# A change to a kernel

A Trainium2 kernel in raw Bass. Each change is traced through the code before it is run; then its result is given, and at the end why.

## The inputs

From the reference program:

~~~python
kernel_name = 'mk_prb_d1_jaxref_r4_dbcecd'
_drawn_inputs = setup_inputs
def setup_inputs(seed: int=0):
    np.random.seed(seed)
    _w = jnp.asarray
    def _L0_attn_setup():
        import jax, jax.numpy as jnp
        import numpy as np
        B, L, D_IN, D_OUT, H, WIN = (1, 512, 256, 256, 16, 64)
        D_H = D_OUT // H
        key = jax.random.key(seed)
        ks = jax.random.split(key, 5)
        s = 0.02
        return {'x': jax.random.normal(ks[0], (B, L, D_IN), dtype=jnp.float32), 'Wq': jax.random.normal(ks[1], (D_IN, D_OUT), dtype=jnp.float32) * s, 'Wk': jax.random.normal(ks[2], (D_IN, D_OUT), dtype=jnp.float32) * s, 'Wv': jax.random.normal(ks[3], (D_IN, D_OUT), dtype=jnp.float32) * s, 'Wo': jax.random.normal(ks[4], (D_OUT, D_IN), dtype=jnp.float32) * s}
    _L0_attn_in = _L0_attn_setup()
    def _L0_ffn_setup():
        import jax, jax.numpy as jnp
        import numpy as np
        EPS = 1e-06
        LN_EPS = 1e-05
        def _absmean_core(W):
            gamma = jnp.mean(jnp.abs(W)) + EPS
            Ws = W / gamma
            Wq = jnp.sign(Ws) * jnp.minimum(jnp.round(jnp.abs(Ws)), 1.0)
            return (Wq, gamma)
        @jax.custom_vjp
        def absmean(W):
            return _absmean_core(W)[0]
        def _absmean_fwd(W):
            Wq, gamma = _absmean_core(W)
            return (Wq, gamma)
        def _absmean_bwd(gamma, g):
            return (g / gamma,)
        absmean.defvjp(_absmean_fwd, _absmean_bwd)
        def layernorm(x, w, b, eps=LN_EPS):
            mu = jnp.mean(x, axis=-1, keepdims=True)
            var = jnp.mean((x - mu) ** 2, axis=-1, keepdims=True)
            return (x - mu) * jax.lax.rsqrt(var + eps) * w + b
        key = jax.random.key(seed)
        k1, k2, k3 = jax.random.split(key, 3)
        d, h = (256, 1024)
        B, T = (8, 512)
        return {'x': jax.random.normal(k1, (B, T, d), jnp.float32), 'W_fc': jax.random.normal(k2, (h, d), jnp.float32), 'ln_w': jnp.ones((h,), jnp.float32), 'ln_b': jnp.zeros((h,), jnp.float32), 'W_proj': jax.random.normal(k3, (d, h), jnp.float32)}
    _L0_ffn_in = _L0_ffn_setup()
    _d = {'L0_attn_x': _L0_attn_in['x'], 'L0_attn_Wq': _L0_attn_in['Wq'], 'L0_attn_Wk': _L0_attn_in['Wk'], 'L0_attn_Wv': _L0_attn_in['Wv'], 'L0_attn_Wo': _L0_attn_in['Wo'], 'L0_ffn_W_fc': _L0_ffn_in['W_fc'], 'L0_ffn_ln_w': _L0_ffn_in['ln_w'], 'L0_ffn_ln_b': _L0_ffn_in['ln_b'], 'L0_ffn_W_proj': _L0_ffn_in['W_proj']}
    _x0 = _d['L0_attn_x']
    _d['L0_attn_x'] = jax.random.normal(jax.random.fold_in(jax.random.key(seed), 1), (8, 512, 256), dtype=_x0.dtype)
    del _x0
    return _d
def setup_inputs(seed=0):
    import zlib
    import numpy as np
    out = dict(_drawn_inputs(seed))
    spreads = {'L0_ffn_ln_w': (1.0, 0.2), 'L0_ffn_ln_b': (0.0, 0.1)}
    factors = {'L0_attn_Wq': 8.0, 'L0_attn_Wk': 8.0, 'L0_attn_Wv': 8.0, 'L0_attn_Wo': 8.0}
    for name, (base, spread) in spreads.items():
        noise = np.random.default_rng([zlib.crc32(name.encode()), seed]).standard_normal(out[name].shape)
        drawn = base * np.exp(spread * noise) if base else spread * noise
        out[name] = jnp.asarray(drawn.astype(out[name].dtype))
    for name, factor in factors.items():
        out[name] = (out[name] * factor).astype(out[name].dtype)
    return out
~~~

## The kernel

This version passes the check below. Parts that the changes do not touch are left out, as marked.

~~~python
import concourse.bass as bass
from concourse import mybir
from contextlib import ExitStack
def attention_and_ternary_ffn(
    nc: bass.Bass,
    x: bass.AP,
    w_q: bass.AP,
    w_k: bass.AP,
    w_v: bass.AP,
    w_o: bass.AP,
    w_fc: bass.AP,
    ln_w: bass.AP,
# ... lines 13 to 15 left out
):
# ... lines 17 to 23 left out
    P = 128
    NB, L, D = x.shape
    HID = w_fc.shape[1]
    H = 16
    DH = D // H
    W = 64
    NT = L // P
    KD = D // P
    NH = HID // P
    NF = NH // 2
    NJ = L // W
    NP = H // 2
    HALF = NJ // 2
    VC = 2 * DH + 1
# ... lines 38 to 42 left out
    with ctx:
        def sb(name, shape, dt):
# ... lines 45 to 51 stand in the diff
        proj_t = sb("proj_t", [P, NH, D], fp16)
        lnw = sb("lnw", [P, NH], fp32)
        lnb = sb("lnb", [P, NH], fp32)
        lnw_s = sb("lnw_s", [P, NH], fp32)
# ... lines 56 to 63 left out
        attn_scale = sb("attn_scale", [P, 1], fp32)
        crow = sb("crow", [1, 2 * D], fp32)
        csum = sb("csum", [P, 2, D], fp32)
        ident = sb("ident", [P, P], fp32)
        ones = sb("ones", [P, P], fp32)
# ... lines 69 to 72 left out
        bn6 = sb("bn6", [P, NT, 6], fp32)
        mv = sb("mv", [P, NT, 2], fp32)
        veps = sb("veps", [P, NT], fp32)
        rstd = sb("rstd", [P, NT], fp32)
        xn = sb("xn", [P, NT, D], fp32)
        res = sb("res", [P, NT, D], fp32)
        xt_hi = sb("xt_hi", [P, KD, L], fp16)
        xt_lo = sb("xt_lo", [P, KD, L], fp16)
        qk_split = sb("qk_split", [P, 2, KD, 2, L], fp16)
# ... lines 82 to 85 left out
        gel = sb("gel", [P, NT, HID], fp32)
# ... lines 87 to 89 left out
        g_hi = sb("g_hi", [P, NH, L], fp16)
        g_lo = sb("g_lo", [P, NH, L], fp16)
        negmax = sb("negmax", [P, NJ, NP], fp32)
        mt = sb("mt", [4 * NP, 2, 2, P], bf16)
        shift = sb("shift", [P, NJ, NP * P], bf16)
        PB = 3
# ... lines 96 to 99 left out
        proj_t32 = flat[:, 0:2 * NH * D].bitcast(fp32).rearrange("p (k n) -> p k n", k=NH)
# ... lines 101 to 110 left out
        rs2 = sb("rs2", [P, NT], fp32)
        nrm2 = sb("nrm2", [P, NT], fp32)
        y_bufs = sb("y_bufs", [P, 3, NT, D], fp32)
        y_tmp, y_ffn, y_out = y_bufs[:, 0], y_bufs[:, 1], y_bufs[:, 2]
        proj_raw = y_bufs[:, 0:2].rearrange("p a t n -> p (a t) n")
        scratch = nc.dram_tensor("qk_scratch", [2, 2, D, L], fp16, kind="Internal").ap()
# ... lines 117 to 131 stand in the diff
        fc_done = event("fc_done", NF)
        sa_done = event("sa_done", NJ)
        mt_done = event("mt_done", 2)
        gt_done = event("gt_done", NF)
        proj_done = event("proj_done", NT)
        st_done = event("st_done", NJ)
        pv_done = event("pv_done", NJ)
        ct_done = event("ct_done", 2)
        wo_done = event("wo_done", NT)
        xt_hi_ready = event("xt_hi_ready", 1)
        qk_hi_ready = event("qk_hi_ready", 2)
        v_hi_ready = event("v_hi_ready", 1)
# ... lines 144 to 151 stand in the diff
        qk_ready = event("qk_ready", 2)
# ... lines 153 to 167 stand in the diff
        res_ready = event("res_ready", 1)
        rstd_ready = event("rstd_ready", 1)
        rstd2_ready = event("rstd2_ready", 1)
        p_lo_ready = event("p_lo_ready", NJ)
        w_loaded = sem("w_loaded")
        fc_loaded = sem("fc_loaded")
        ln_loaded = sem("ln_loaded")
        pool_const = sem("pool_const")
        consts_ready = sem("consts_ready")
# ... lines 177 to 185 stand in the diff
        scales_ready = sem("scales_ready")
        w_hi_ready = sem("w_hi_ready")
# ... lines 188 to 240 stand in the diff
                    sp.dma_start(scratch[s, part].rearrange("(k p) n -> p k n", p=P),
                                 qk_split[:, s, :, part]).then_inc(*sig(scratch_written[s]))
            def load_stack(b, s):
                wait(sp, b, scratch_written[s], 2)
                for half in range(2):
                    for a in range(2):
                        for c in range(2):
                            r = half * 4 * DH + (a * 2 + c) * DH
                            src = scratch[s, a if s == 0 else c].rearrange("(u d i) n -> u d i n", u=2, d=DH)[half]
                            if s == 0:
                                src = src.rearrange("d i (j q) -> d (i j) q", q=W)
                                dst = q_stack[r:r + DH].rearrange("p i j (u q) -> p (i j) u q", u=2)[:, :, half]
                            else:
                                dst = k_stack[r:r + DH, :, W:]
                            sp.dma_start(dst, src).then_inc(*sig(stacks_loaded))
            def shift_values(b):
                for part, ready in enumerate((v_hi_ready, v_ready)):
                    wait(sp, b, ready, 1)
                    sp.dma_start(v_odd[0:W, part, 1:NT], v_even[W:P, part, 0:NT - 1]).then_inc(*sig(v_shifted))
                    sp.dma_start(v_odd[W:P, part], v_even[0:W, part]).then_inc(*sig(v_shifted))
            def load_shift(b, h):
                wait(sp, b, mt_ready, h + 1)
                for c in range(2):
                    sp.dma_start(shift[W + c:W + c + 1, h * HALF:(h + 1) * HALF, :], mt[:, h, c, :]).then_inc(
                        *sig(shift_loaded[h]))
            def store(b, t):
                wait(sp, b, y_ready, t + 1)
                sp.dma_start(out[b, t * P:(t + 1) * P, :], y_out[:, t]).then_inc(*sig(stored))
            load_x(0)
            for i, w in enumerate((w_q, w_k, w_v, w_o)):
                sp.dma_start(w_raw[:, i], w.rearrange("(k p) n -> p k n", p=P)).then_inc(w_loaded, 16)
            sp.dma_start(lnw[:], ln_w).then_inc(ln_loaded, 16)
# ... lines 273 to 319 stand in the diff
            steps = [0]
            def step(ins):
# ... lines 322 to 324 left out
            def token_rstd(b):
                wait(pool, b, veps_ready, 1)
                g.tensor_tensor(rstd[:], veps[:], expo[:], ALU.pow).then_inc(*sig(rstd_ready))
            def hidden_rstd(b):
# ... lines 329 to 337 stand in the diff
                g.tensor_tensor(p_lo[:, j % PB], probs[:, j % PB], p_hi[:, j % PB], ALU.subtract).then_inc(
                    *sig(p_lo_ready))
# ... lines 340 to 345 left out
            g.affine_select(out=oh, in_=oh, compare_op=ALU.not_equal, fill=1.0, base=0,
                            pattern=[[0, 2], [1, W]], channel_multiplier=-1).then_inc(onehot_ready, 1)
# ... lines 348 to 360 left out
            for m in (mask_q[0:W].rearrange("p f u k -> p (f u) k"), mask_k[0:W]):
# ... lines 362 to 364 left out
                step(g.affine_select(out=m, in_=m, compare_op=ALU.is_ge, fill=NEG, base=W,
                                     pattern=[[0, n], [-1, P]], channel_multiplier=1))
            step(g.memset(mask_q[0:W, 1, :, 0:W], NEG))
            step(g.memset(mask_k[0:W, 1, 0:W], NEG))
            g.memset(mask_k[W:W + 2, :, :], 1.0).then_inc(consts_ready, 1)
# ... lines 370 to 407 stand in the diff
                s.activation(squares[:, t], gel[:, t], ACT.Square, accum_out=gsum[:, 1, t:t + 1]).then_inc(*sig(square_ready))
            def exp(b, j):
# ... lines 410 to 468 stand in the diff
            act.wait_ge(scales_ready, 1)
            for i in range(2):
                s.activation(w_hi[:, i], w_raw[:, i], ACT.Copy, scale=inv2[:, i:i + 1]).then_inc(w_hi_ready, 1)
            xt_upper(0)
            for i in range(2, 4):
                s.activation(w_hi[:, i], w_raw[:, i], ACT.Copy, scale=inv2[:, i:i + 1]).then_inc(w_hi_ready, 1)
            qk_upper(0, 0)
            qk_upper(0, 1)
# ... lines 477 to 488 stand in the diff
            pre = [0]
            def link_pre(ins):
                pre[0] += 1
                ins.then_inc(dve_pre, 1)
                dve.wait_ge(dve_pre, pre[0])
            def link(ins, b, name, n):
# ... lines 495 to 503 stand in the diff
                    last = v.bn_aggr(mv[:, t], bn6[:, t])
# ... lines 505 to 540 stand in the diff
                wait(dve, b, square_ready, NT)
                link(v.scalar_tensor_tensor(out=msq[:], in0=gsum[:, 0], scalar=-1.0 / (HID * HID), in1=gsum[:, 0],
                                            op0=ALU.mult, op1=ALU.mult), b, moment_step, 1)
                link(v.scalar_tensor_tensor(out=var2[:], in0=gsum[:, 1], scalar=1.0 / HID, in1=msq[:],
                                            op0=ALU.mult, op1=ALU.add), b, moment_step, 2)
                v.tensor_scalar(mean2[:], gsum[:, 0], -1.0 / HID, None, ALU.mult)
                v.tensor_scalar(var2[:], var2[:], 0.0, LN_EPS, ALU.max, ALU.add).then_inc(*sig(var_ready))
            def hidden_scales(b):
                wait(dve, b, rstd2_ready, 1)
                v.tensor_scalar(rs2[:], rstd2[:], pow2[:, 4:5], None, ALU.mult)
                link(v.tensor_tensor(nrm2[:], mean2[:], rstd2[:], ALU.mult), b, moment_step, 3)
            def add_projection(b, t):
# ... lines 553 to 566 stand in the diff
                    part = slice(a * W, (a + 1) * W)
                    last = v.tensor_tensor(ctxn[part, j], pv[part, :, a * DH:(a + 1) * DH],
                                           rden[part, j].unsqueeze(2).broadcast_to([W, NP, DH]), ALU.mult)
                last.then_inc(*sig(ctx_ready))
# ... lines 571 to 637 stand in the diff
                            apply_absolute_value=True)
            dve.wait_ge(ln_loaded, 32)
            v.tensor_reduce(red[:, 4:5], lnw[:], AX.X, ALU.max, apply_absolute_value=True).then_inc(red_ready, 1)
            normalize(0)
# ... lines 642 to 672 left out
            v.scalar_tensor_tensor(out=fc_t[:], in0=fc_raw, scalar=theta[:, 0:1], in1=bl,
                                   op0=ALU.is_gt, op1=ALU.subtract).then_inc(ternary_ready, 1)
            v_lower(0)
            dve.wait_ge(ternary_ready, 1)
            bl = below.rearrange("p (k n) -> p k n", k=NH)
            link_pre(v.tensor_scalar(bl, proj_raw, ntheta[:, 1:2], None, ALU.is_lt))
            v.scalar_tensor_tensor(out=proj_t32, in0=proj_raw, scalar=theta[:, 1:2], in1=bl,
# ... lines 680 to 694 stand in the diff
            PARTS = ((0, 0), (0, 1), (1, 0))
            xt = (xt_hi, xt_lo)
            wt = (w_hi, w_lo)
            gt = (g_hi, g_lo)
# ... lines 699 to 705 stand in the diff
                        for t in range(NT):
                            last = nc.tensor.transpose(ps[:, k, t * P:(t + 1) * P], xn[:, t, k * P:(k + 1) * P],
                                                       ident[:])
                    last.then_inc(*sig(xt_done))
# ... lines 710 to 715 stand in the diff
                            for pw, px in PARTS:
                                last = mm(ps[:, m], wt[pw][:, n, k, m * P:(m + 1) * P], xt[px][:, k],
                                          start=(i == 0), stop=(i == 3 * KD - 1))
# ... lines 719 to 724 stand in the diff
                            for px, pw in PARTS:
                                last = mm(ps[:, t // 2, (t % 2) * D:(t % 2 + 1) * D],
                                          xt[px][:, k, t * P:(t + 1) * P], wt[pw][:, 2, k],
                                          start=(i == 0), stop=(i == 3 * KD - 1))
# ... lines 729 to 734 stand in the diff
                            for px in range(2):
                                last = mm(ps[:, a], xt[px][:, k, n * P:(n + 1) * P], fc_t[:, k, a * L:(a + 1) * L],
                                          start=(i == 0), stop=(i == 2 * KD - 1))
                                i += 1
                    last.then_inc(*sig(fc_done))
# ... lines 740 to 755 left out
                elif kind == "st":
                    if n % HALF == 0:
                        wait(pe, b, shift_loaded[n // HALF], 2)
                    for a in range(2):
                        mm(ps[:, a], mask_k[:, 1 if n == 0 else 0], shift[:, n, a * 512:(a + 1) * 512],
                           start=True, stop=False)
                        for u in range(4):
                            i = a * 4 + u
                            last = mm(ps[:, a, u * P:(u + 1) * P], k_stack[:, i, n * W:n * W + P],
                                      q_stack[:, i, n], start=False, stop=(u == 3))
                    last.then_inc(*sig(st_done))
                elif kind == "gt":
                    wait(pe, b, gelu_ready, NT)
                    for a in range(2):
                        for t in range(NT):
                            last = nc.tensor.transpose(ps[:, a, t * P:(t + 1) * P],
                                                       gel[:, t, (2 * n + a) * P:(2 * n + a + 1) * P], ident[:])
                    last.then_inc(*sig(gt_done))
# ... lines 774 to 779 stand in the diff
                                      start=(i == 0 and pg == 0), stop=(i == NH - 1 and pg == 1))
                    last.then_inc(*sig(proj_done))
                elif kind == "pv":
# ... lines 783 to 786 left out
                    for i in range(NP):
                        for k, (pp, pw) in enumerate(PARTS):
                            last = mm(ps[:, i * VC:(i + 1) * VC], ps_hl[pp][:, n % PB, i], vals[:, pw, n // 2, i],
                                      start=(k == 0), stop=(k == 2))
                    last.then_inc(*sig(pv_done))
                elif kind == "ct":
                    wait(pe, b, ctx_ready, (n + 1) * HALF)
                    for i in range(HALF):
                        last = nc.tensor.transpose(ps[:, i * P:(i + 1) * P],
                                                   ctxn[:, n * HALF + i].rearrange("p u d -> p (u d)"), ident[:])
# ... lines 797 to 802 stand in the diff
                            last = mm(ps[:, 0:D], cts[pc][:, u, n * P:(n + 1) * P], wt[pw][:, 3, u],
# ... lines 804 to 838 stand in the diff
    import concourse.bacc as _bacc
# ... lines 840 to 865 left out
~~~

## The check

Each version is built for the chip and then run in the instruction-level simulator with its race detector on. The run must end, and the outputs must be finite and agree with the reference within bounds. A version can fail by a data race, a semaphore race, a deadlock, NaN or inf, wrong values, a read of memory that it has not written, or a refusal by the build. The simulator fills memory that was never written with NaN and refuses most reads of bytes that still belong to an earlier tile. The race detector takes semaphore waits and drains, with what follows from them, as order. Queue order serves between TensorE's matmuls and transposes, except in the row-tile case below; on another engine it does not order a compute instruction's write after an earlier compute instruction's read, whatever the distance. It also counts as data races, when nothing orders them, two engines on one PSUM bank and 32-partition quadrant, reads included; two matmuls from different row tiles of one tiling mode into one bank and quadrant; and two Pool instructions in which different Q7 cores both read or both write the same 16 partitions, the cores being counted from each operand's start partition. A wait on an engine's compute instruction covers its earlier compute instructions. Most reads of SBUF or PSUM bytes last written under another tensor's name are refused, padding included.

## Change 1, to the kernel above

~~~diff
--- before.py
+++ after.py
@@ -45,7 +45,7 @@
             return ctx.enter_context(nc.sbuf_tensor(name, shape, dt))
         def sem(name):
             return ctx.enter_context(nc.semaphore(name))
-        x_in = sb("x_in", [P, NT, D], fp32)
+        x_in = sb("x_in", [P, 2, NT, D], fp32)
         w_hi = sb("w_hi", [P, 4, KD, D], fp16)
         w_lo = sb("w_lo", [P, 4, KD, D], fp16)
         fc_t = sb("fc_t", [P, KD, HID], fp16)
@@ -117,15 +117,15 @@
         big = [ctx.enter_context(nc.psum_tensor(f"big{i}", [P, 2, 512], fp32)) for i in range(3)]
         small = [ctx.enter_context(nc.psum_tensor(f"small{i}", [P, 512], fp32)) for i in range(2)]
         PER = {}
-        def event(name, per, unit=1, ahead=0):
-            PER[name] = (sem(name), per * unit, unit, per * unit if ahead else 0)
+        def event(name, per, unit=1):
+            PER[name] = (sem(name), per, unit)
             return name
-        x_loaded = event("x_loaded", 1, 16)
+        x_loaded = [event(f"x_loaded{i}", 1, 16) for i in range(2)]
         scratch_written = [event(f"scratch_written{s}", 2, 16) for s in range(2)]
         stacks_loaded = event("stacks_loaded", 16, 16)
         v_shifted = event("v_shifted", 4, 16)
         shift_loaded = [event(f"shift_loaded{h}", 2, 16) for h in range(2)]
-        stored = event("stored", NT, 16, ahead=1)
+        stored = event("stored", NT, 16)
         xt_done = event("xt_done", 1)
         qk_done = event("qk_done", 2)
         v_done = event("v_done", 1)
@@ -144,8 +144,12 @@
         gelu_ready = event("gelu_ready", NF)
         square_ready = event("square_ready", NF)
         exp_ready = event("exp_ready", NJ)
-        p_hi_ready = event("p_hi_ready", NJ, ahead=1)
+        p_hi_ready = event("p_hi_ready", NJ)
         ct_hi_ready = event("ct_hi_ready", 2)
+        crow_done = event("crow_done", 1)
+        csum_done = event("csum_done", 1)
+        crow_copied = event("crow_copied", 1)
+        csum_copied = event("csum_copied", 1)
         xn_ready = event("xn_ready", 1)
         veps_ready = event("veps_ready", 1)
         xt_ready = event("xt_ready", 1)
@@ -153,15 +157,15 @@
         v_ready = event("v_ready", 1)
         g_hi_ready = event("g_hi_ready", NH)
         g_ready = event("g_ready", NH)
-        max_ready = event("max_ready", NJ, ahead=1)
-        mt_ready = event("mt_ready", 2, ahead=1)
+        max_ready = event("max_ready", NJ)
+        mt_ready = event("mt_ready", 2)
         var_ready = event("var_ready", 1)
-        proj_added = event("proj_added", NT, ahead=1)
+        proj_added = event("proj_added", NT)
         ffn_ready = event("ffn_ready", NT)
         rden_ready = event("rden_ready", NJ)
-        ctx_ready = event("ctx_ready", NJ, ahead=1)
-        ct_ready = event("ct_ready", 2, ahead=1)
-        y_ready = event("y_ready", NT, ahead=1)
+        ctx_ready = event("ctx_ready", NJ)
+        ct_ready = event("ct_ready", 2)
+        y_ready = event("y_ready", NT)
         ln_step = event("ln_step", 2)
         moment_step = event("moment_step", 3)
         max_step = event("max_step", 2)
@@ -177,9 +181,6 @@
         dve_pre = sem("dve_pre")
         red_ready = sem("red_ready")
         red_done = sem("red_done")
-        crow_done = sem("crow_done")
-        crow_ready = sem("crow_ready")
-        csum_done = sem("csum_done")
         onehot_ready = sem("onehot_ready")
         tiles_zeroed = sem("tiles_zeroed")
         shift_filled = sem("shift_filled")
@@ -188,53 +189,47 @@
         w_ready = sem("w_ready")
         ternary_ready = sem("ternary_ready")
         proj_t_ready = sem("proj_t_ready")
-        csum_ready = sem("csum_ready")
         def count(b, name, n):
-            _, per, unit, start = PER[name]
-            return b * per + (n * unit + start)
+            _, per, unit = PER[name]
+            return (b * per + n) * unit
         def wait(eng, b, name, n):
             eng.wait_ge(PER[name][0], count(b, name, n))
+        def wait_before(eng, b, name):
+            if b > 0:
+                eng.wait_ge(PER[name][0], count(b, name, 0))
         def sig(name):
             return PER[name][0], PER[name][2]
-        def start_ahead(eng, *names):
-            for name in names:
-                eng.sem_inc(PER[name][0], PER[name][3])
-        FRONT = [("xt", 0), ("qk", 0), ("qk", 1), ("v", 0), ("fc", 0), ("fc", 1), ("fc", 2), ("fc", 3), ("gt", 0), ("gt", 1)]
-        BOTH = [("sa", 0), ("sa", 1), ("sa", 2), ("gt", 2), ("sa", 3), ("gt", 3), ("sa", 4), ("mt", 0), ("sa", 5), ("sa", 6),
-                ("sa", 7), ("xt", 0), ("mt", 1), ("proj", 0), ("proj", 1), ("st", 0), ("st", 1), ("proj", 2), ("st", 2),
-                ("qk", 0), ("pv", 0), ("st", 3), ("qk", 1), ("pv", 1), ("st", 4), ("proj", 3), ("pv", 2), ("st", 5), ("pv", 3),
-                ("st", 6), ("pv", 4), ("st", 7), ("fc", 0), ("pv", 5), ("ct", 0), ("fc", 1), ("pv", 6), ("fc", 2), ("pv", 7),
-                ("wo", 0), ("wo", 1), ("fc", 3), ("ct", 1), ("v", 0), ("wo", 2), ("wo", 3), ("gt", 0), ("gt", 1)]
-        BACK = [j for j in BOTH if j not in FRONT]
+        FIRST = [("xt", 0), ("qk", 0), ("qk", 1), ("fc", 0), ("fc", 1), ("v", 0), ("fc", 2), ("fc", 3), ("gt", 0), ("gt", 1),
+                 ("gt", 2), ("gt", 3), ("crow", 0), ("csum", 0), ("proj", 0), ("proj", 1), ("proj", 2), ("proj", 3)]
+        PERIOD = [("xt", 0), ("fc", 0), ("fc", 1), ("sa", 0), ("sa", 1), ("fc", 2), ("sa", 2), ("sa", 3), ("fc", 3), ("sa", 4),
+                  ("mt", 0), ("sa", 5), ("qk", 0), ("sa", 6), ("sa", 7), ("qk", 1), ("mt", 1), ("st", 0), ("st", 1), ("gt", 0),
+                  ("pv", 0), ("st", 2), ("pv", 1), ("gt", 1), ("st", 3), ("pv", 2), ("st", 4), ("gt", 2), ("pv", 3), ("st", 5),
+                  ("pv", 4), ("gt", 3), ("st", 6), ("pv", 5), ("ct", 0), ("st", 7), ("pv", 6), ("wo", 0), ("wo", 1), ("pv", 7),
+                  ("v", 0), ("ct", 1), ("proj", 0), ("wo", 2), ("wo", 3), ("proj", 1), ("proj", 2), ("proj", 3)]
+        FRONT = [j for j in PERIOD if j in FIRST]
+        ORDER = [(0, kind, n) for kind, n in FIRST]
+        for b in range(NB):
+            ORDER += [(b + 1 if (kind, n) in FRONT else b, kind, n) for kind, n in PERIOD
+                      if (kind, n) not in FRONT or b + 1 < NB]
         READ_OUT = {"xt": xt_ready, "qk": qk_ready, "v": v_ready, "fc": gelu_ready, "sa": max_ready,
                     "mt": mt_ready, "gt": g_ready, "proj": proj_added, "st": p_hi_ready,
-                    "pv": ctx_ready, "ct": ct_ready, "wo": y_ready}
+                    "pv": ctx_ready, "ct": ct_ready, "wo": y_ready, "crow": crow_copied, "csum": csum_copied}
         IN_BIG = ("xt", "qk", "v", "fc", "sa", "st", "gt")
-        def emptied(kind, n):
-            return READ_OUT[kind], (2 * (n + 1) if kind == "gt" else n + 1)
-        slot = {}
+        slot, before = {}, {}
         for ring, is_big in ((big, True), (small, False)):
-            for i, j in enumerate([j for j in BOTH if (j[0] in IN_BIG) == is_big]):
+            jobs = [j for j in ORDER if (j[1] in IN_BIG) == is_big]
+            for i, j in enumerate(jobs):
                 slot[j] = ring[i % len(ring)]
-        def wait_slot(eng, b, order, i):
-            mine = slot[order[i]]
-            ahead = [j for j in order[:i] if slot[j] is mine]
-            if ahead:
-                kind, n = ahead[-1]
-                wait(eng, b + 1 if (kind, n) in FRONT and order is not FRONT else b, *emptied(kind, n))
-            elif order is not FRONT:
-                backs = [j for j in BOTH if slot[j] is mine and j not in FRONT]
-                fronts = [j for j in BOTH if slot[j] is mine and j in FRONT]
-                kind, n = backs[-1]
-                assert PER[READ_OUT[kind]][3] and kind != "gt"
-                wait(eng, b, READ_OUT[kind], n + 1 - PER[READ_OUT[kind]][1])
-                for kind, n in fronts:
-                    wait(eng, b, *emptied(kind, n))
+                before[j] = jobs[i - len(ring)] if i >= len(ring) else None
+        def wait_slot(eng, job):
+            if before[job]:
+                b, kind, n = before[job]
+                wait(eng, b, READ_OUT[kind], 2 * (n + 1) if kind == "gt" else n + 1)
         block = ctx.enter_context(nc.Block())
         @block.sync
         def _(sp):
             def load_x(b):
-                sp.dma_start(x_in[:], x[b].rearrange("(t p) d -> p t d", p=P)).then_inc(*sig(x_loaded))
+                sp.dma_start(x_in[:, b % 2], x[b].rearrange("(t p) d -> p t d", p=P)).then_inc(*sig(x_loaded[b % 2]))
             def write_scratch(b, s):
                 for part, ready in enumerate((qk_hi_ready, qk_ready)):
                     wait(sp, b, ready, s + 1)
@@ -273,47 +268,36 @@
             sp.dma_start(lnb[:], ln_b).then_inc(ln_loaded, 16)
             sp.dma_start(fc_raw, w_fc.rearrange("(k p) n -> p k n", p=P)).then_inc(fc_loaded, 16)
             sp.dma_start(proj_raw, w_proj.rearrange("(k p) n -> p k n", p=P)).then_inc(fc_loaded, 16)
-            start_ahead(sp, stored)
-            for s in range(2):
-                write_scratch(0, s)
+            load_x(1)
+            write_scratch(0, 0)
+            write_scratch(0, 1)
             sp.wait_ge(tiles_zeroed, 1)
-            for s in range(2):
-                load_stack(0, s)
+            load_stack(0, 0)
+            load_stack(0, 1)
             shift_values(0)
-            wait(sp, 0, res_ready, 1)
-            wait(sp, 0, xn_ready, 1)
-            load_x(1)
             sp.wait_ge(shift_filled, 1)
-            for b in range(NB - 1):
-                nxt = (b + 2) % NB
-                for v in [nxt * (L * D) * 4, b * (L * D) * 4, count(b, st_done, NJ)] + [
-                        count(b, mt_ready, h + 1) for h in range(2)] + [
-                        count(b, y_ready, t + 1) for t in range(NT)] + [
-                        count(b + 1, name, n) for name, n in (
-                            (qk_hi_ready, 1), (qk_hi_ready, 2), (qk_ready, 1), (qk_ready, 2), (res_ready, 1),
-                            (scratch_written[0], 2), (v_hi_ready, 1), (v_ready, 1), (xn_ready, 1))]:
-                    pass
+            for b in range(NB):
                 load_shift(b, 0)
+                if b + 1 < NB:
+                    write_scratch(b + 1, 0)
                 load_shift(b, 1)
-                write_scratch(b + 1, 0)
-                write_scratch(b + 1, 1)
-                wait(sp, b, st_done, NJ)
-                load_stack(b + 1, 0)
-                load_stack(b + 1, 1)
-                wait(sp, b + 1, xn_ready, 1)
-                wait(sp, b + 1, res_ready, 1)
-                load_x(nxt)
-                shift_values(b + 1)
+                if b + 1 < NB:
+                    write_scratch(b + 1, 1)
+                if b + 2 < NB:
+                    wait(sp, b, xn_ready, 1)
+                    wait(sp, b, res_ready, 1)
+                    load_x(b + 2)
+                if b + 1 < NB:
+                    wait(sp, b, st_done, NJ)
+                    load_stack(b + 1, 0)
+                    load_stack(b + 1, 1)
                 store(b, 0)
                 store(b, 1)
+                if b + 1 < NB:
+                    shift_values(b + 1)
                 store(b, 2)
                 store(b, 3)
-            last = NB - 1
-            load_shift(last, 0)
-            load_shift(last, 1)
-            for t in range(NT):
-                store(last, t)
-            wait(sp, last, stored, NT)
+            wait(sp, NB - 1, stored, NT)
         @block.gpsimd
         def _(pool):
             g = nc.gpsimd
@@ -329,9 +313,9 @@
                 wait(pool, b, var_ready, 1)
                 g.tensor_tensor(rstd2[:], var2[:], expo[:], ALU.pow).then_inc(*sig(rstd2_ready))
             def residual(b):
-                wait(pool, b, x_loaded, 1)
-                wait(pool, b, proj_added, 0)
-                g.tensor_tensor(res[:], x_in[:], csum[:, 1:2, :].broadcast_to([P, NT, D]), ALU.add).then_inc(
+                wait(pool, b // 2, x_loaded[b % 2], 1)
+                wait_before(pool, b, proj_added)
+                g.tensor_tensor(res[:], x_in[:, b % 2], csum[:, 1:2, :].broadcast_to([P, NT, D]), ALU.add).then_inc(
                     *sig(res_ready))
             def lower_part(b, j):
                 wait(pool, b, p_hi_ready, j + 1)
@@ -370,38 +354,35 @@
             pool.wait_ge(consts_ready, 1)
             pool.wait_ge(red_ready, 2)
             g.partition_all_reduce(redall[:, 5:7], red[:, 5:7], P, bass.bass_isa.ReduceOp.add).then_inc(red_done, 1)
-            pool.wait_ge(csum_ready, 1)
+            hidden_rstd(0)
+            wait(pool, 0, csum_copied, 1)
             residual(0)
-            for b in range(NB - 1):
-                for v in [count(b, name, n) for name, n in ((var_ready, 1), *((p_hi_ready, j + 1) for j in range(NJ)))] + [
-                        count(b + 1, name, n) for name, n in ((veps_ready, 1), (x_loaded, 1), (proj_added, 0))]:
-                    pass
-                token_rstd(b + 1)
-                hidden_rstd(b)
+            token_rstd(1)
+            for b in range(NB):
+                if b + 1 < NB:
+                    residual(b + 1)
+                    hidden_rstd(b + 1)
                 for j in range(NJ):
                     lower_part(b, j)
-                residual(b + 1)
-            last = NB - 1
-            hidden_rstd(last)
-            for j in range(NJ):
-                lower_part(last, j)
+                    if j == 4 and b + 2 < NB:
+                        token_rstd(b + 2)
         @block.scalar
         def _(act):
             s = nc.scalar
             def xt_upper(b):
                 wait(act, b, xt_done, 1)
-                s.activation(xt_hi[:], slot["xt", 0][:], ACT.Copy).then_inc(*sig(xt_hi_ready))
+                s.activation(xt_hi[:], slot[b, "xt", 0][:], ACT.Copy).then_inc(*sig(xt_hi_ready))
             def qk_upper(b, i):
                 wait(act, b, qk_done, i + 1)
-                s.activation(qk_split[:, i, :, 0, :], slot["qk", i][:], ACT.Copy).then_inc(*sig(qk_hi_ready))
+                s.activation(qk_split[:, i, :, 0, :], slot[b, "qk", i][:], ACT.Copy).then_inc(*sig(qk_hi_ready))
             def v_upper(b):
                 wait(act, b, v_done, 1)
                 s.activation(v_even[:, 0, :, :, 0:2 * DH],
-                             slot["v", 0][:].rearrange("p k (t i d) -> p (k t) i d", i=NP, d=2 * DH),
+                             slot[b, "v", 0][:].rearrange("p k (t i d) -> p (k t) i d", i=NP, d=2 * DH),
                              ACT.Copy).then_inc(*sig(v_hi_ready))
             def gelu(b, t):
                 wait(act, b, fc_done, t + 1)
-                s.activation(gel[:, t], slot["fc", t][:].rearrange("p a n -> p (a n)"), ACT.Gelu,
+                s.activation(gel[:, t], slot[b, "fc", t][:].rearrange("p a n -> p (a n)"), ACT.Gelu,
                              accum_out=gsum[:, 0, t:t + 1]).then_inc(*sig(gelu_ready))
             def square(b, t):
                 wait(act, b, gelu_ready, t + 1)
@@ -410,59 +391,56 @@
                 wait(act, b, st_done, j + 1)
                 if j >= PB:
                     wait(act, b, pv_done, j - PB + 1)
-                st = slot["st", j][:].rearrange("p a (u n) -> p (a u) n", n=P)
+                st = slot[b, "st", j][:].rearrange("p a (u n) -> p (a u) n", n=P)
                 s.activation(probs[:, j % PB], st, ACT.Exp, scale=exp_scale[:, 0:1]).then_inc(*sig(exp_ready))
                 s.activation(p_hi[:, j % PB], st, ACT.Exp, scale=exp_scale[:, 0:1]).then_inc(*sig(p_hi_ready))
             def context_upper(b, h):
                 wait(act, b, ct_done, h + 1)
                 s.activation(ct_hi[:].rearrange("p u (j q) -> p j u q", q=W)[:, h * HALF:(h + 1) * HALF],
-                             slot["ct", h][:].rearrange("p (j u q) -> p j u q", u=2, q=W),
+                             slot[b, "ct", h][:].rearrange("p (j u q) -> p j u q", u=2, q=W),
                              ACT.Copy).then_inc(*sig(ct_hi_ready))
             def gelu_upper(b, c):
                 wait(act, b, gt_done, c + 1)
                 for a in range(2):
                     i = 2 * c + a
-                    s.activation(g_hi[:, i], slot["gt", c][:, a], ACT.Copy, scale=lnw_s[:, i:i + 1]).then_inc(
+                    s.activation(g_hi[:, i], slot[b, "gt", c][:, a], ACT.Copy, scale=lnw_s[:, i:i + 1]).then_inc(
                         *sig(g_hi_ready))
-            def both(b, front):
+            def period(b):
                 f = b + 1
-                square(b, 0)
-                square(b, 1)
-                square(b, 2)
-                gelu_upper(b, 2)
-                square(b, 3)
-                gelu_upper(b, 3)
+                front = f < NB
                 if front:
                     xt_upper(f)
+                    wait(act, b, var_ready, 1)
+                    gelu(f, 0)
+                    gelu(f, 1)
+                    square(f, 0)
+                    square(f, 1)
+                    gelu(f, 2)
+                    square(f, 2)
+                    gelu(f, 3)
+                    square(f, 3)
+                    qk_upper(f, 0)
+                    qk_upper(f, 1)
                 exp(b, 0)
                 exp(b, 1)
+                if front:
+                    gelu_upper(f, 0)
                 exp(b, 2)
                 if front:
-                    qk_upper(f, 0)
+                    gelu_upper(f, 1)
                 exp(b, 3)
-                if front:
-                    qk_upper(f, 1)
                 exp(b, 4)
+                if front:
+                    gelu_upper(f, 2)
                 exp(b, 5)
+                if front:
+                    gelu_upper(f, 3)
                 exp(b, 6)
+                context_upper(b, 0)
                 exp(b, 7)
                 if front:
-                    wait(act, b, gt_done, NF)
-                    wait(act, b, var_ready, 1)
-                    gelu(f, 0)
-                context_upper(b, 0)
-                if front:
-                    gelu(f, 1)
-                    gelu(f, 2)
-                    gelu(f, 3)
+                    v_upper(f)
                 context_upper(b, 1)
-                if front:
-                    wait(act, b, pv_done, NJ)
-                    v_upper(f)
-                    wait(act, b, proj_done, NT)
-                    gelu_upper(f, 0)
-                    gelu_upper(f, 1)
-            start_ahead(act, p_hi_ready)
             act.wait_ge(onehot_ready, 1)
             s.activation(shift[:].rearrange("p j (u q) -> p (j u) q", q=W),
                          onehot[:, 0:W].unsqueeze(1).broadcast_to([P, NJ * H, W]), ACT.Copy).then_inc(shift_filled, 1)
@@ -477,12 +455,11 @@
             v_upper(0)
             for t in range(NT):
                 gelu(0, t)
-            act.wait_ge(w_ready, 1)
-            gelu_upper(0, 0)
-            gelu_upper(0, 1)
-            for b in range(NB - 1):
-                both(b, True)
-            both(NB - 1, False)
+                square(0, t)
+            for c in range(NF):
+                gelu_upper(0, c)
+            for b in range(NB):
+                period(b)
         @block.vector
         def _(dve):
             v = nc.vector
@@ -495,9 +472,9 @@
                 ins.then_inc(*sig(name))
                 wait(dve, b, name, n)
             def statistics(b):
-                wait(dve, b, x_loaded, 1)
+                wait(dve, b // 2, x_loaded[b % 2], 1)
                 for t in range(NT):
-                    last = v.bn_stats(bn6[:, t], x_in[:, t])
+                    last = v.bn_stats(bn6[:, t], x_in[:, b % 2, t])
                 link(last, b, ln_step, 1)
                 v.memset(veps[:], 0.0)
                 for t in range(NT):
@@ -505,36 +482,38 @@
                 link(last, b, ln_step, 2)
                 v.tensor_scalar(veps[:], mv[:, :, 1], LN_EPS, None, ALU.add).then_inc(*sig(veps_ready))
             def normalize(b):
+                if b > 0:
+                    wait(dve, b - 1, xt_done, 1)
                 wait(dve, b, rstd_ready, 1)
                 for t in range(NT):
-                    last = v.tensor_scalar(xn[:, t], x_in[:, t], mv[:, t, 0:1], rstd[:, t:t + 1],
+                    last = v.tensor_scalar(xn[:, t], x_in[:, b % 2, t], mv[:, t, 0:1], rstd[:, t:t + 1],
                                            ALU.subtract, ALU.mult)
                 last.then_inc(*sig(xn_ready))
             def xt_lower(b):
                 wait(dve, b, xt_hi_ready, 1)
-                v.tensor_tensor(xt_lo[:], slot["xt", 0][:], xt_hi[:], ALU.subtract).then_inc(*sig(xt_ready))
+                v.tensor_tensor(xt_lo[:], slot[b, "xt", 0][:], xt_hi[:], ALU.subtract).then_inc(*sig(xt_ready))
             def qk_lower(b, i):
                 wait(dve, b, qk_hi_ready, i + 1)
-                v.tensor_tensor(qk_split[:, i, :, 1, :], slot["qk", i][:], qk_split[:, i, :, 0, :],
+                v.tensor_tensor(qk_split[:, i, :, 1, :], slot[b, "qk", i][:], qk_split[:, i, :, 0, :],
                                 ALU.subtract).then_inc(*sig(qk_ready))
             def v_lower(b):
                 wait(dve, b, v_hi_ready, 1)
                 v.tensor_tensor(v_even[:, 1, :, :, 0:2 * DH],
-                                slot["v", 0][:].rearrange("p k (t i d) -> p (k t) i d", i=NP, d=2 * DH),
+                                slot[b, "v", 0][:].rearrange("p k (t i d) -> p (k t) i d", i=NP, d=2 * DH),
                                 v_even[:, 0, :, :, 0:2 * DH], ALU.subtract).then_inc(*sig(v_ready))
             def gelu_lower(b, c):
                 for a in range(2):
                     i = 2 * c + a
                     wait(dve, b, g_hi_ready, i + 1)
-                    v.scalar_tensor_tensor(out=g_lo[:, i], in0=slot["gt", c][:, a], scalar=lnw_s[:, i:i + 1],
+                    v.scalar_tensor_tensor(out=g_lo[:, i], in0=slot[b, "gt", c][:, a], scalar=lnw_s[:, i:i + 1],
                                            in1=g_hi[:, i], op0=ALU.mult, op1=ALU.subtract).then_inc(*sig(g_ready))
             def maximum(b, j):
                 wait(dve, b, sa_done, j + 1)
-                v.tensor_reduce(negmax[:, j], slot["sa", j][:].rearrange("p a (u k) -> p (a u) k", k=P),
+                v.tensor_reduce(negmax[:, j], slot[b, "sa", j][:].rearrange("p a (u k) -> p (a u) k", k=P),
                                 AX.X, ALU.max, negate=True).then_inc(*sig(max_ready))
             def split_maxima(b, h):
                 wait(dve, b, mt_done, h + 1)
-                row = slot["mt", h][0:4 * NP, 0:P]
+                row = slot[b, "mt", h][0:4 * NP, 0:P]
                 link(v.tensor_copy(mt[:, h, 0], row), b, max_step, h + 1)
                 v.tensor_tensor(mt[:, h, 1], row, mt[:, h, 0], ALU.subtract).then_inc(*sig(mt_ready))
             def hidden_moments(b):
@@ -553,14 +532,14 @@
                 wait(dve, b, proj_done, t + 1)
                 if t == 0:
                     wait(dve, b, res_ready, 1)
-                v.scalar_tensor_tensor(out=y_tmp[:, t], in0=slot["proj", t][:, 0:D], scalar=rs2[:, t:t + 1],
+                v.scalar_tensor_tensor(out=y_tmp[:, t], in0=slot[b, "proj", t][:, 0:D], scalar=rs2[:, t:t + 1],
                                        in1=res[:, t], op0=ALU.mult, op1=ALU.add).then_inc(*sig(proj_added))
                 wait(dve, b, proj_added, t + 1)
                 v.scalar_tensor_tensor(out=y_ffn[:, t], in0=csum[:, 0], scalar=nrm2[:, t:t + 1],
                                        in1=y_tmp[:, t], op0=ALU.mult, op1=ALU.add).then_inc(*sig(ffn_ready))
             def scale_context(b, j):
                 wait(dve, b, pv_done, j + 1)
-                pv = slot["pv", j][:, 0:NP * VC].rearrange("p (u c) -> p u c", c=VC)
+                pv = slot[b, "pv", j][:, 0:NP * VC].rearrange("p (u c) -> p u c", c=VC)
                 v.reciprocal(rden[:, j], pv[:, :, 2 * DH]).then_inc(*sig(rden_ready))
                 wait(dve, b, rden_ready, j + 1)
                 for a in range(2):
@@ -571,67 +550,69 @@
             def context_lower(b, h):
                 wait(dve, b, ct_hi_ready, h + 1)
                 v.tensor_tensor(ct_lo[:].rearrange("p u (j q) -> p j u q", q=W)[:, h * HALF:(h + 1) * HALF],
-                                slot["ct", h][:].rearrange("p (j u q) -> p j u q", u=2, q=W),
+                                slot[b, "ct", h][:].rearrange("p (j u q) -> p j u q", u=2, q=W),
                                 ct_hi[:].rearrange("p u (j q) -> p j u q", q=W)[:, h * HALF:(h + 1) * HALF],
                                 ALU.subtract).then_inc(*sig(ct_ready))
             def add_attention(b, t):
                 wait(dve, b, wo_done, t + 1)
                 if t == 0:
-                    wait(dve, b, stored, 0)
-                    wait(dve, b, ffn_ready, NT)
-                v.scalar_tensor_tensor(out=y_out[:, t], in0=slot["wo", t][:, 0:D], scalar=attn_scale[:, 0:1],
+                    wait_before(dve, b, stored)
+                v.scalar_tensor_tensor(out=y_out[:, t], in0=slot[b, "wo", t][:, 0:D], scalar=attn_scale[:, 0:1],
                                        in1=y_ffn[:, t], op0=ALU.mult, op1=ALU.add).then_inc(*sig(y_ready))
-            def both(b, front):
+            def period(b):
                 f = b + 1
+                front = f < NB
+                if front:
+                    xt_lower(f)
                 maximum(b, 0)
                 maximum(b, 1)
                 maximum(b, 2)
-                if front:
-                    statistics(f)
                 maximum(b, 3)
-                gelu_lower(b, 2)
+                maximum(b, 4)
                 split_maxima(b, 0)
-                maximum(b, 4)
-                gelu_lower(b, 3)
-                if front:
-                    wait(dve, b, xt_done, 1)
-                    normalize(f)
                 maximum(b, 5)
-                hidden_moments(b)
+                if front:
+                    qk_lower(f, 0)
                 maximum(b, 6)
                 maximum(b, 7)
                 split_maxima(b, 1)
                 if front:
-                    xt_lower(f)
-                hidden_scales(b)
-                add_projection(b, 0)
-                add_projection(b, 1)
-                add_projection(b, 2)
-                if front:
-                    qk_lower(f, 0)
+                    qk_lower(f, 1)
+                    hidden_moments(f)
+                    gelu_lower(f, 0)
                 scale_context(b, 0)
-                if front:
-                    qk_lower(f, 1)
                 scale_context(b, 1)
-                add_projection(b, 3)
+                if front:
+                    gelu_lower(f, 1)
+                if f + 1 < NB:
+                    statistics(f + 1)
                 scale_context(b, 2)
+                if front:
+                    gelu_lower(f, 2)
                 scale_context(b, 3)
+                if f + 1 < NB:
+                    normalize(f + 1)
                 scale_context(b, 4)
+                if front:
+                    gelu_lower(f, 3)
+                    hidden_scales(f)
                 scale_context(b, 5)
                 context_lower(b, 0)
                 scale_context(b, 6)
-                scale_context(b, 7)
                 add_attention(b, 0)
                 add_attention(b, 1)
+                scale_context(b, 7)
+                if front:
+                    v_lower(f)
                 context_lower(b, 1)
                 if front:
-                    v_lower(f)
+                    add_projection(f, 0)
                 add_attention(b, 2)
                 add_attention(b, 3)
                 if front:
-                    gelu_lower(f, 0)
-                    gelu_lower(f, 1)
-            start_ahead(dve, max_ready, mt_ready, proj_added, ctx_ready, ct_ready, y_ready)
+                    add_projection(f, 1)
+                    add_projection(f, 2)
+                    add_projection(f, 3)
             statistics(0)
             dve.wait_ge(w_loaded, 64)
             v.tensor_reduce(red[:, 0:4], w_raw.rearrange("p a k n -> p a (k n)"), AX.X, ALU.max,
@@ -680,15 +661,22 @@
                                    op0=ALU.is_gt, op1=ALU.subtract).then_inc(proj_t_ready, 1)
             dve.wait_ge(proj_t_ready, 1)
             v.tensor_copy(proj_t[:], proj_t32).then_inc(ternary_ready, 1)
-            dve.wait_ge(crow_done, 1)
-            v.tensor_copy(crow[:], small[0][0:1, :]).then_inc(crow_ready, 1)
-            dve.wait_ge(csum_done, 1)
-            v.tensor_copy(csum[:].rearrange("p a n -> p (a n)"), small[1][:]).then_inc(csum_ready, 1)
             gelu_lower(0, 0)
             gelu_lower(0, 1)
-            for b in range(NB - 1):
-                both(b, True)
-            both(NB - 1, False)
+            gelu_lower(0, 2)
+            gelu_lower(0, 3)
+            wait(dve, 0, crow_done, 1)
+            v.tensor_copy(crow[:], slot[0, "crow", 0][0:1, :]).then_inc(*sig(crow_copied))
+            wait(dve, 0, csum_done, 1)
+            v.tensor_copy(csum[:].rearrange("p a n -> p (a n)"), slot[0, "csum", 0][:]).then_inc(*sig(csum_copied))
+            hidden_moments(0)
+            statistics(1)
+            normalize(1)
+            hidden_scales(0)
+            for t in range(NT):
+                add_projection(0, t)
+            for b in range(NB):
+                period(b)
         @block.tensor
         def _(pe):
             mm = nc.tensor.matmul
@@ -699,7 +687,8 @@
             cts = (ct_hi, ct_lo)
             ps_hl = (p_hi, p_lo)
             def job(b, kind, n):
-                ps = slot[kind, n]
+                ps = slot[b, kind, n]
+                wait_slot(pe, (b, kind, n))
                 if kind == "xt":
                     wait(pe, b, xn_ready, 1)
                     for k in range(KD):
@@ -710,6 +699,8 @@
                 elif kind == "qk":
                     if n == 0:
                         wait(pe, b, xt_ready, 1)
+                    if b == 0:
+                        pe.wait_ge(w_ready, n + 1)
                     for m in range(KD):
                         i = 0
                         for k in range(KD):
@@ -719,6 +710,8 @@
                                 i += 1
                     last.then_inc(*sig(qk_done))
                 elif kind == "v":
+                    if b == 0:
+                        pe.wait_ge(w_ready, 3)
                     for t in range(NT):
                         i = 0
                         for k in range(KD):
@@ -729,6 +722,10 @@
                                 i += 1
                     last.then_inc(*sig(v_done))
                 elif kind == "fc":
+                    if n == 0:
+                        wait(pe, b, xt_ready, 1)
+                    if b == 0:
+                        pe.wait_ge(ternary_ready, 1)
                     for a in range(2):
                         i = 0
                         for k in range(KD):
@@ -774,6 +771,8 @@
                 elif kind == "proj":
                     if n == 0:
                         wait(pe, b, g_ready, NH)
+                    if b == 0:
+                        pe.wait_ge(ternary_ready, 2)
                     for i in range(NH):
                         for pg in range(2):
                             last = mm(ps[:, 0:D], gt[pg][:, i, n * P:(n + 1) * P], proj_t[:, i],
@@ -797,6 +796,8 @@
                     last.then_inc(*sig(ct_done))
                 elif kind == "wo":
                     wait(pe, b, ct_ready, n // 2 + 1)
+                    if b == 0:
+                        pe.wait_ge(w_ready, 4)
                     i = 0
                     for u in range(2):
                         for pc, pw in PARTS:
@@ -804,35 +805,20 @@
                                       start=(i == 0), stop=(i == 5))
                             i += 1
                     last.then_inc(*sig(wo_done))
-            def run(b, order):
-                for i, (kind, n) in enumerate(order):
-                    wait_slot(pe, b, order, i)
-                    job(b + 1 if (kind, n) in FRONT and order is not FRONT else b, kind, n)
+                elif kind == "crow":
+                    pe.wait_ge(consts_ready, 1)
+                    pe.wait_ge(proj_t_ready, 1)
+                    for c, vec in enumerate((lnw, lnb)):
+                        for i in range(NH):
+                            last = mm(ps[0:1, c * D:(c + 1) * D], vec[:, i:i + 1], proj_t32[:, i],
+                                      start=(i == 0), stop=(i == NH - 1))
+                    last.then_inc(*sig(crow_done))
+                elif kind == "csum":
+                    wait(pe, b, crow_copied, 1)
+                    mm(ps[:], ones[0:1, :], crow[:], start=True, stop=True).then_inc(*sig(csum_done))
             pe.wait_ge(pool_const, 3)
-            for i, (kind, n) in enumerate(FRONT):
-                if kind == "qk":
-                    pe.wait_ge(w_ready, n + 1)
-                if kind == "v":
-                    pe.wait_ge(w_ready, 3)
-                if kind == "fc" and n == 0:
-                    pe.wait_ge(ternary_ready, 1)
-                wait_slot(pe, 0, FRONT, i)
-                job(0, kind, n)
-            pe.wait_ge(consts_ready, 1)
-            pe.wait_ge(proj_t_ready, 1)
-            for c, vec in enumerate((lnw, lnb)):
-                for i in range(NH):
-                    last = mm(small[0][0:1, c * D:(c + 1) * D], vec[:, i:i + 1], proj_t32[:, i],
-                              start=(i == 0), stop=(i == NH - 1))
-            last.then_inc(crow_done, 1)
-            pe.wait_ge(crow_ready, 1)
-            mm(small[1][:], ones[0:1, :], crow[:], start=True, stop=True).then_inc(csum_done, 1)
-            pe.wait_ge(csum_ready, 1)
-            pe.wait_ge(ternary_ready, 2)
-            pe.wait_ge(w_ready, 4)
-            for b in range(NB - 1):
-                run(b, BOTH)
-            run(NB - 1, BACK)
+            for b, kind, n in ORDER:
+                job(b, kind, n)
 _OUT_SHAPE = (8, 512, 256)
 def kernel(**inputs):
     import numpy as _np
~~~

### Trace

1. The hunks in order.
 - `x_in` becomes [P, 2, NT, D]: +4 KiB per partition.
 - `event` loses `ahead`; `x_loaded` becomes two semaphores.
 - Four crow/csum events replace plain semaphores.
 - `count` becomes `(b*per+n)*unit`; `wait_before` is added.
 - `FIRST`, `PERIOD`, `ORDER`, `slot` and `before` replace FRONT/BOTH and the old `wait_slot`.
 - The SP program is reordered, with loads two ahead.
 - Pool: residual and rstd move one batch earlier.
 - ACT and DVE: new `period`; four gelu/square/gt jobs run early.
 - PE: one `ORDER` loop with waits folded into `job`.

2. Counts. `stored`: per 4, unit 16; wait(b,t) is (4b+t)*16. `x_loaded[i]`: per 1, unit 16; batch b waits for (b//2+1)*16. Batches 0 and 2 share a semaphore; load_x(2) follows waits on xn_ready and res_ready of batch 0, both downstream of the first load. `gt` uses g_ready with per NH=8, count 2(n+1). These agree.

3. Ring of big. FIRST big jobs: xt, qk0, qk1, fc0, fc1, v, fc2, fc3, gt0-3, which is 12 jobs. xt→big0, qk0→1, qk1→2, fc0→0, fc1→1, v→2, fc2→0, fc3→1, gt0→2, gt1→0, gt2→1, gt3→2. PERIOD has xt(1), fc(4), sa(8), qk(2), st(8), gt(4), v(1) = 28. The ring index runs on globally, and `before` names the exact predecessor. FRONT includes xt, fc, qk, gt, v, proj, as crow and csum are not in PERIOD.

4. Prologue order on each engine. PE: xt, qk0, qk1, fc0 (waits xt_ready), fc1 (waits qk_ready 1), v (waits qk_ready 2), fc2 (waits gelu 1), fc3 (gelu 2), gt0 (waits v_ready, then gelu_ready NT). ACT: qk_upper 0 and 1, then v_upper(0) before gelu(0,0). v is PE's sixth job and needs qk_ready and `w_ready` 3, neither of which waits for gelu, so it runs without gelu. DVE's v_lower(0) sits after fc_t and waits on v_hi_ready; proj_t follows. PE's fc0 needs ternary_ready 1, made before v_lower. That closes. gt0→gt1 waits gelu_ready 3, gt2 gelu 4, gt3 g_ready 2: DVE gelu_lower(0,0) follows ACT gelu_upper(0,0), which follows gelu and square. gelu_upper reads lnw_s: ACT formerly waited `act.wait_ge(w_ready, 1)` before it, now removed. Is lnw_s ordered otherwise? lnw_s is written in omitted lines, presumably by DVE before w_ready. ACT waits gt_done(0,1); gt0 was issued on PE after qk0, which waited w_ready 1, so the order carries through.

5. crow: small slot 0, csum slot 1, proj0 slot 0 waiting crow_copied, proj1 slot 1 waiting csum_copied. `crow` reads proj_t32 in `flat`, and proj_t_ready precedes it. What else aliases `flat`? Probably `probs` and its neighbours; exp(0) writes after st, and st follows crow on PE through small/big work. ACT's exp waits st_done, which covers earlier PE instructions. proj_raw aliases y_bufs 0:2; add_projection(0) writes y_tmp on DVE after the copies. fc_raw and w_raw lie in left-out lines. `squares` and `gel` may alias `fc_raw`, `w_raw` or `below`: only `gel = sb(...)` shows its own storage.

6. Now square(0,t) runs early on ACT, in the prologue, and writes `squares`, whose definition is left out. Formerly square(0,0) ran after gelu_upper(0,1), which waited gt_done and w_ready. If `squares` shared `flat`, PE's crow reads of proj_t32 might be live. The lines that decide this are left out. In the steady state square(f) precedes exp(b) and, should `squares` overlap probs, the readers of batch b-1 would matter. DVE at the time of square(0,t) could be doing proj_t32. This stays open.

7. Steady state PE, b=0: xt(1), fc(1,0), fc(1,1), sa 0, sa 1, fc 2, sa 2, sa 3, fc 3, sa 4, mt0, ... Does xt(1) overwrite xt_hi while fc(0)/v(0) read it? ACT xt_upper(1) waits xt_done(1), and PE instructions before it cover v(0) and fc(0). For later b, v(f) sits late in PERIOD, before the next xt. This holds.

8. gelu(1,t) writes gel: readers are gt(0) and square(0). ACT waits fc_done(1,0), later on PE than gt(0). gsum is rewritten after var_ready(0); mean2 is read from gsum by an instruction before var_ready, and the wait covers earlier ones. gelu_upper(1) overwrites g_hi: gt_done(1,0) must follow proj(0) on PE, and it does. g_lo: DVE waits g_hi_ready, so it follows too.

9. DVE order in period 0: xt_lower(1), max 0..4, split 0, max 5, qk_lower(1,0), max 6, 7, split 1, qk_lower(1,1), hidden_moments(1), gelu_lower(1,0), scale 0. PE: qk0 precedes sa6; qk1; mt1. qk1 then mt1 on PE, while DVE does split 1 before qk_lower 1; mt1 needs max_ready, max 7 done. st0's slot: the big sequence in PERIOD is xt, fc0, fc1, sa0, sa1, fc2, sa2, sa3, fc3, sa4, sa5, qk0, sa6, sa7, qk1, st0, st1, gt0, st2, gt1, st3, st4, gt2, st5, gt3, st6, st7, v. st0 waits sa6, st1 waits sa7, gt0 waits qk1, st2 waits st0 p_hi, gt1 waits st1, st3 waits gt0's g_ready 2, st4 waits st2, gt2 waits gt1's g_ready, st5 waits st3, gt3 waits st4, st6 waits gt2, st7 waits st5, v waits gt3.

10. ACT: exp0, exp1, gelu_upper 0, exp2, gelu_upper 1, exp3, exp4, gelu_upper 2, exp5, gelu_upper 3, exp6, context_upper 0, exp7, v_upper, context_upper 1. exp3 waits pv0; PE's pv0 comes after gt0. Pool's lower_part feeds pv. DVE: scale 0, scale 1, gelu_lower 1, statistics(2), scale 2, gelu_lower 2, scale 3, normalize(2), scale 4, gelu_lower 3, hidden_scales, scale 5, context_lower 0, scale 6, add_attention 0 and 1, scale 7. PE: pv5, ct0, st7, pv6, wo0, wo1, pv7. Small ring: mt0, mt1, pv0..5, ct0, pv6, wo0, wo1, pv7, ct1, proj0, wo2, wo3, proj1-3 — period 20 jobs, depth 2. ct0 waits pv4, pv6 waits pv5, wo0 waits ct0's ct_ready, wo1 waits pv6, pv7 waits wo0, ct1 waits wo1, proj0 waits pv7, wo2 waits ct1, wo3 waits proj0, proj1 waits wo2. DVE issues context_lower 1, add_projection 0, attention 2 and 3. No cycle.

11. statistics(2) overwrites bn6, mv and veps: mv read by normalize(1) on DVE earlier. Does DVE need a wait for same-engine reuse? The detector does not let queue order on DVE place a write after an earlier read. For prologue statistics(1): normalize(0) feeds the same chain. veps(2) against Pool token_rstd(1): normalize(1) waited rstd_ready. rstd: Pool token_rstd(2) at j==4 waits veps_ready(2), after normalize(1). Fine.

12. normalize(2) writes xn: waits xt_done(1). In the prologue normalize(1) waits rstd_ready(1); Pool's token_rstd(1) follows hidden_rstd(0) and residual(0), which waits csum_copied — earlier on DVE. hidden_scales(0) waits rstd2_ready, produced. Pool then does residual(1), which waits `proj_added` count(1,0)=4: DVE add_projection(0,0..3) precede period. DVE's t=0 waits res_ready(0). Good. But residual(1) overwrites res with proj_added waited. hidden_rstd(1) precedes lower_part(0,·) on Pool and waits var_ready(1), from hidden_moments(1) on DVE after qk_lower(1,1) and before scale 0. It needs square(1,3), on ACT before exp 0. No cycle.

13. hidden_moments(1) writes mean2, var2 and msq; mean2 read by nrm2(0), linked. rs2 and nrm2: hidden_scales(1) overwrites rs2 read by add_projection(0,t): proj_added was waited at t=3 in the same function. nrm2 is read by the y_ffn instruction, signalling ffn_ready, which formerly met `wait(dve, b, ffn_ready, NT)` in add_attention, now removed. y_ffn(0,3) write is then read by add_attention(0,3): same-engine read-after-write. Is it ordered? Between them DVE waits sa_done and pv_done of batch 0. Does PE carry ffn_ready? PE waits proj_added only, emitted by the y_tmp instruction before y_ffn(0,3). But max_ready(0,0), later on DVE, covers earlier DVE instructions, and PE mt waits max_ready; pv_done then follows it, and DVE waits pv_done(0,·). So y_ffn(0,·) is ordered before add_attention(0).

14. y_ffn(1,0) is written by add_projection(1,0) between add_attention(0,1) and (0,2). It overwrites y_ffn[:,0], read by add_attention(0,0). y_ready(0,1) must reach DVE: PE's pv7 waits wo0's y_ready; DVE scale 7 waits pv_done(0,8). For t=1, y_ffn(1,1) follows add_attention(0,3) on DVE; ct1 waits wo1's y_ready, so covered. For t=2, proj1's slot waits wo2's y_ready 3, so proj_done 2 covers it. For t=3, proj2 waits wo3's y_ready 4: covered. y_tmp(1,t) against y_ffn(0,t) reads: all older, covered. nrm2(1) after y_ffn(0,3) read: covered by step 13's chain.

15. SP: store(0,0) waits y_ready; shift_values(1) after store 1 waits v_ready(1). v(1) sits before ct1, wo2. load_stack(1) waits st_done(0,8). shift_values(1) overwrites v_odd read by pv(0,6): v_hi_ready(1) follows v_done(1), PE order after pv7. v_upper writes v_even likewise after v_done. v_shifted reads of v_even by SP DMA batch 0: pv waits v_shifted in left-out lines. qk_split(1) overwritten by ACT while scratch DMAs of batch 0 read: sa waits stacks_loaded, downstream. PE's sa(0,0) precedes qk0(1), so qk_done carries that. SP write_scratch(1,0) comes after load_shift(0,0), waits qk_ready(1,1): DVE issues it after split 0. load_shift(0,1) after it needs split 1, later. write_scratch(1,1) waits qk_lower(1,1). No cycle. Scratch reads are finished by stacks_loaded for the same reason.

16. `add_attention` t=0, `wait_before(stored)`: DVE at b=1 waits 64, all stores of batch 0 issued; store(0,3)'s own wait needs only batch 0, and the batch 1 signals that SP waits for ahead of it are made in period 0. SP then load_shift(1,0) is ahead of store(1). Batch 1's load_x(3) waits xn_ready(1) and res_ready(1). Fine. mt(1) overwritten against load_shift(0): st waits shift_loaded, DVE passes via pv_done.

17. Semaphore races: x_loaded split in two avoids mixed loads. Space grows 4 KiB; the printed buffers do not give a total (`flat` and others are left out). Weighing: `squares` aliasing (step 6) is the riskiest unseen spot. Batch 0's gsum[:,1] and var_ready chain is closed; the square(f) write follows, on ACT, PE's fc_done(f). If `squares` lay on PSUM or `flat`, square(0,0) would race DVE proj work, but the printed lines do not show it. The riskiest printed access is y_ffn(1,0) over add_attention(0,0), closed by pv7's slot wait. A pass is forecast, with a data race as the main alternative.

Verdict before the run: it passes the check (chance of passing: 66 in 100).

### Result

The version passed the check.

## Why change 1 passed

A near version failed with a semaphore race:

~~~text
SemaphoreRace: SP (I-61) increments semaphore 100:x_loaded from 16 to 32 and is not ordered after DVE (I-1271)'s wait for it >= 16, which can be met by SP (I-52) (incremented it to 16) and also by this update: on hardware the wait may pass after either.
~~~

From that version to this one:

~~~diff
--- before.py
+++ after.py
@@ -121,5 +121,5 @@
             PER[name] = (sem(name), per, unit)
             return name
-        x_loaded = event("x_loaded", 1, 16)
+        x_loaded = [event(f"x_loaded{i}", 1, 16) for i in range(2)]
         scratch_written = [event(f"scratch_written{s}", 2, 16) for s in range(2)]
         stacks_loaded = event("stacks_loaded", 16, 16)
@@ -230,5 +230,5 @@
         def _(sp):
             def load_x(b):
-                sp.dma_start(x_in[:, b % 2], x[b].rearrange("(t p) d -> p t d", p=P)).then_inc(*sig(x_loaded))
+                sp.dma_start(x_in[:, b % 2], x[b].rearrange("(t p) d -> p t d", p=P)).then_inc(*sig(x_loaded[b % 2]))
             def write_scratch(b, s):
                 for part, ready in enumerate((qk_hi_ready, qk_ready)):
@@ -314,5 +314,5 @@
                 g.tensor_tensor(rstd2[:], var2[:], expo[:], ALU.pow).then_inc(*sig(rstd2_ready))
             def residual(b):
-                wait(pool, b, x_loaded, 1)
+                wait(pool, b // 2, x_loaded[b % 2], 1)
                 wait_before(pool, b, proj_added)
                 g.tensor_tensor(res[:], x_in[:, b % 2], csum[:, 1:2, :].broadcast_to([P, NT, D]), ALU.add).then_inc(
@@ -473,5 +473,5 @@
                 wait(dve, b, name, n)
             def statistics(b):
-                wait(dve, b, x_loaded, 1)
+                wait(dve, b // 2, x_loaded[b % 2], 1)
                 for t in range(NT):
                     last = v.bn_stats(bn6[:, t], x_in[:, b % 2, t])
~~~

The place that could most easily have broken is the early load of batch 1. `load_x(1)` is issued in the SP prologue without waiting for any reader of batch 0's load. With one semaphore, both loads would count on `x_loaded`. A wait for 16 could then be met by either load's increments.

The near version's message shows this: SP (I-61) raises `x_loaded` from 16 to 32 and is not ordered after DVE (I-1271)'s wait for 16, which SP (I-52) should meet. Those are `load_x(1)`, the wait in `statistics(0)` and `load_x(0)`: eight other loads stand between the two in the SP program, and no other DVE wait on `x_loaded` is for 16.

The passing version keeps one semaphore per half of `x_in`: `sig(x_loaded[b % 2])`, waited by `wait(dve, b // 2, x_loaded[b % 2], 1)` and the Pool line in `residual`. The next load on the same semaphore is `load_x(b + 2)`, issued only after `wait(sp, b, xn_ready, 1)` and `wait(sp, b, res_ready, 1)`. Both signals follow the waits on batch b's load.

The rule comes from the message. The DMA page of the Trainium skill supports it: two DMAs in flight on one semaphore can fill each other's count, so each in-flight slot needs its own.

The kernel before the change kept one semaphore safely, because `load_x(1)` came after `wait(sp, 0, res_ready, 1)` and `wait(sp, 0, xn_ready, 1)`.

The trace in hindsight. Step 2 decided it: it ties load_x(2) to xn_ready and res_ready of batch 0. Step 17 adds that the split "avoids mixed loads".

Step 14 holds: the call in scale 7 is `wait(dve, b, pv_done, j + 1)` with j = 7, a count of 8, and pv7 on PE has waited for wo0's `y_ready`. Step 1 is wrong in one detail that changes nothing: `residual(b + 1)` stays in pass b of the Pool loop and moves only from its end to its start, while the two rstd calls do move one batch earlier.

Steps 4 and 5 guess at the left-out writers of lnw_s and the aliases of `flat`; step 6 rests on the left-out `squares`; step 15 on left-out v_shifted waits. The pass settles these in the simulator, the race in step 6 included; chip behaviour is not run.

To carry over. When a change issues a second DMA load before the first one's readers have waited, check that each load in flight has its own semaphore or that the waits take the total of the loads sharing one, as with `w_loaded` and 64 here, and that each later reuse of a semaphore is ordered after every wait on its earlier count or after the increments that those waits counted.
